# A change to a kernel

A Trainium2 kernel in raw Bass. Each change is traced through the code before it is run; then its result is given, and at the end why.

## The inputs

From the reference program:

~~~python
kernel_name = 'mk_conv_attn_hybrid_d2_conv_nhwc128_r4_942bb1'
~~~

The reference program's inputs, by name, type and shape:

~~~text
x: float32 [16, 56, 56, 32]
L0_conv_norm1_g: float32 [32]
L0_conv_norm1_b: float32 [32]
L0_conv_qkv_w: float32 [96, 32]
L0_conv_qkv_b: float32 [96]
L0_conv_out_w: float32 [32, 32]
L0_conv_out_b: float32 [32]
L0_conv_pe_table: float32 [4, 169]
L0_conv_norm2_g: float32 [32]
L0_conv_norm2_b: float32 [32]
L0_conv_mlp_w1: float32 [128, 32]
L0_conv_mlp_b1: float32 [128]
L0_conv_mlp_w2: float32 [32, 128]
L0_conv_mlp_b2: float32 [32]
L1_attn_Wq: float32 [32, 32]
L1_attn_bq: float32 [32]
L1_attn_Wk: float32 [32, 32]
L1_attn_bk: float32 [32]
L1_attn_Wv: float32 [32, 32]
L1_attn_bv: float32 [32]
L1_ffn_gate_w: float32 [16, 32]
L1_ffn_gate_b: float32 [16]
L1_ffn_weight1: float32 [16, 33, 128]
L1_ffn_weight2: float32 [16, 129, 32]
~~~

## The kernel

This version passes the check below. Parts that the changes do not touch are left out, as marked.

~~~python
from contextlib import ExitStack
import numpy as np
import concourse.bass as bass
from concourse import mybir
F32 = mybir.dt.float32
F16 = mybir.dt.float16
ALU = mybir.AluOpType
ACT = mybir.ActivationFunctionType
AX_X = mybir.AxisListType.X
B, H, W, C = 16, 56, 56, 32
S = H * W
WS, SHIFT, NH = 7, 3, 4
HD = C // NH
HIDDEN = 4 * C
L = WS * WS
GB = 4
G = B // GB
NC = H // WS
CT = WS * W
NU = W // WS // 2
HALO = H + SHIFT
SP = W // 2
PI = S // SP
T = 128
NT = -(-S // T)
TL = S - (NT - 1) * T
KN = 448
NK = S // KN
QC = 4 * T
NQ = -(-S // QC)
E, TOP, EH = 16, 8, 128
DEPTH = 4
LAG = 2
PB = 8
NEG = -3.0e38
VS_REP, VS_FOLD, VS_BV = 1, 5, 6
VS_GN = VS_BV + 2 + 2 * G
VS_STAGE0 = VS_GN + 2
CONST = {}
# ... lines 40 to 44 left out
NCONST = _at
# ... lines 46 to 48 left out
    def put(name, value):
        at, w = CONST[name]
        c[:, at:at + w] = value
# ... lines 52 to 72 left out
def conv_attention_moe(nc, a, cst_d, out):
    ctx = ExitStack()
    with ctx:
        ctx.enter_context(nc.allow_non_contiguous_dma("small weights, token rows"))
        def sb(name, shape, dt=F32):
            return ctx.enter_context(nc.sbuf_tensor(name, shape, dt))
        def sem(name):
            return ctx.enter_context(nc.semaphore(name))
        xa_d = nc.dram_tensor("xa_scratch", (B * C, S), F32, kind="Internal").ap()
        res_d = nc.dram_tensor("res_scratch", (B * C, S), F32, kind="Internal").ap()
# ... lines 83 to 111 left out
        ARENA = 21600
        arena = sb("arena", [128, ARENA])
        at = [0]
        def carve(n, parts=128):
            v = arena[0:parts, at[0]:at[0] + n]
            at[0] += n
            assert at[0] <= ARENA
            return v
# ... lines 120 to 139 left out
        xa = carve(CT)
        rt = carve(CT)
        at[0] = 0
        xr = carve(S, 96)
        q2 = [carve(S // 2).bitcast(F16) for _ in range(2)]
        k2 = [carve(S // 2).bitcast(F16) for _ in range(2)]
        hi = carve(KN).bitcast(F16).rearrange("p (i n) -> p i n", i=2)
        pk = carve(DEPTH * 2 * QC).rearrange("p (i n) -> p i n", i=DEPTH)
        vf = [carve(NT * C).rearrange("p (t n) -> p t n", t=NT) for _ in range(2)]
        ua = carve(QC)
        res = [carve(NT * C).rearrange("p (t c) -> p t c", t=NT) for _ in range(2)]
        mxp = carve(4 * 8).rearrange("p (t n) -> p t n", t=4)
        mq = carve(8)
        rden = carve(8)
        oa = carve(2 * 4 * C).rearrange("p (i t c) -> p i t c", i=2, t=4)
        lnc = carve(NT * C).rearrange("p (t c) -> p t c", t=NT)
        lnq = carve(NT * C).rearrange("p (t c) -> p t c", t=NT)
        lnv = carve(5 * NT).rearrange("p (i t) -> p i t", i=5)
# ... lines 158 to 173 left out
        ps = ctx.enter_context(nc.psum_tensor("ps", [128, 8, 512], F32))
        def cv(name, parts=128, at_=0):
            o, w = CONST[name]
            return cst[at_:at_ + parts, o:o + w]
# ... lines 178 to 197 left out
        att = {n: sem("attn_" + n) for n in (
            "load", "prod", "hi", "vprod", "vcopy", "score1", "mxp", "maxall", "mrow", "mcopy", "score2", "exp",
            "av", "acopy", "out", "rden", "o", "tok", "ln", "ss", "xf", "ring")}
# ... lines 201 to 204 left out
        VB_, PT_, XB, YB, ZB = 2, 3, 5, 6, 7
        x_d = a["x"].rearrange("b h w c -> b (h w) c")
        out_d = out.rearrange("b h w c -> b (h w) c")
        def col(v):
            return v.rearrange("(n o) -> n o", o=1)
        def image(g, row, rows):
            return ximg[:, bass.ds(g * HALO + row, rows), :]
        def tile_rows(t):
            return T if t < NT - 1 else TL
        def chunk_tiles(c):
            return range(4 * c, min(4 * c + 4, NT))
        def chunk_cols(c):
            return min(QC, S - QC * c)
        steps2 = []
        for c in range(NQ - 1):
            for t in range(0, NT - 1, 2):
                steps2.append((c, [(t, 0), (t + 1, QC)], [(T, 0, 2, QC)]))
            steps2.append((c, [(NT - 1, 0)], [(TL, 0, 1, QC)]))
        per = QC // TL
        steps2.append((NQ - 1, [(t, TL * t) for t in range(2 * per)], [(T, 0, 2, QC)]))
        steps2.append((NQ - 1, [(t, TL * (t - 2 * per)) for t in range(2 * per, NT)], [(T, 0, 1, QC), (TL, 1, 1, TL)]))
        NSTEP = len(steps2)
        assert NT == 3 * per + 1 and NSTEP % DEPTH == 0
        first_of = [[x[0] for x in steps2].index(c) for c in range(NQ)]
        last_of = [first_of[c + 1] - 1 for c in range(NQ - 1)] + [NSTEP - 1]
        def sums_at(x):
            y = x - LAG
            k = (y + (NSTEP if y < 0 else 0)) - first_of[steps2[y][0]]
            if k == NT // 2:
                return [y]
            return [y - 1, y] if k % 2 else []
        summed_at = [x + LAG for x in last_of]
        out_at = [x + LAG + 1 for x in last_of]
        over_at = [x + LAG + 2 for x in last_of]
        def chunks_at(when, x):
            return [(c, 0) for c in range(NQ) if when[c] == x] + [(c, 1) for c in range(NQ) if when[c] == x + NSTEP]
        NV = -(-NT // 7)
        FP = NK * NT
        lead = [("proj", n) for n in range(2 * NK)] + [("value", n) for n in range(NV)] + \
               [("max", k) for k in range(NK * 4)]
        jobs = [("max", k) for k in range(NK * 4, FP)] + lead
        NJ = len(jobs)
        def jobs_until(x):
            return min(NJ, NJ * (x + 1) // (NSTEP - 3))
        def jobs_at(x, last):
            part = range(jobs_until(x - 1) if x else 0, jobs_until(x))
            return [(j, *jobs[j]) for j in part if not (last and j >= FP - 28)]
        turn_at = {}
        for c in range(1, NQ):
            need = min(NK * 4 * (c + 1), FP) - 28
            turn_at[min(x for x in range(NSTEP) if jobs_until(x) >= need) + 1] = c
        turn_at[min(x for x in range(NSTEP) if jobs_until(x) >= NJ) + 1] = NQ
        assert all(x <= (first_of + [NSTEP])[c] - 1 for x, c in turn_at.items()) and len(turn_at) == NQ
        LN_AT = 8
        NX = -(-NT // 4)
        weights = 5 + 2 + 9 * GB + 1 + 12 + 2 + PB
        @block.sync
        def _(sp):
            sp.dma_start(cst[:, :], cst_d).then_inc(s_cst, 16)
            count = [0]
            def load(dst, src):
                sp.dma_start(dst, src).then_inc(s_w, 16)
                count[0] += 1
            def load_input(g):
                if g:
                    sp.wait_ge(s_xorder, g)
                sp.dma_start(xin.rearrange("p b n c -> p b (n c)"), x_d[GB * g:GB * (g + 1)].rearrange("b (p n) c -> p b (n c)", p=PI))\
                  .then_inc(s_xin, 16)
# ... lines 273 to 313 left out
            def load_image(b):
                if isinstance(b, int):
                    xa_i, res_i = xa_b[b], res_b[b]
                else:
                    xa_i, res_i = (v[bass.ds(b, 1)].rearrange("o p n -> (o p) n") for v in (xa_b, res_b))
                sp.dma_start(xr[0:C, :], xa_i).then_inc(att["load"], 16)
                sp.dma_start(xr[2 * C:3 * C, :], res_i).then_inc(att["load"], 16)
# ... lines 321 to 337 left out
        def _(pool):
# ... lines 339 to 347 left out
            def subtract(v, u):
                i = u % 2
                pool.wait_ge(conv["max"], v + 1)
                s3 = sc[0:113, i, :].rearrange("p (m k) -> p m k", k=L)
                pool.tensor_tensor(s3, s3, mx[0:113, i, :].rearrange("p (m o) -> p m o", o=1)
                                   .broadcast_to([113, GB * NH, L]), ALU.subtract).then_inc(conv["sub"], 1)
            def probabilities(v, u):
                i = u % 2
                pool.wait_ge(conv["rsum"], v + 1)
                pool.tensor_tensor(pr[0:113, i, :].rearrange("p (m k) -> p m k", k=64)[:, :, 0:L],
                                   ex[0:113, i, :].rearrange("p (m k) -> p m k", k=L),
                                   mx[0:113, 2 + i, :].rearrange("p (m o) -> p m o", o=1)
                                   .broadcast_to([113, GB * NH, L]), ALU.mult).then_inc(conv["prob"], 1)
            def residual(n):
                pool.wait_ge(ln[2]["norm"], n + 1)
                if not (isinstance(n, int) and n == 0):
                    pool.wait_ge(conv["stored"], n * 32)
                pool.tensor_tensor(rt[:, :], t1[:, :], xa[:, :], ALU.add).then_inc(conv["rt"], 1)
            def chunk(it, post=True, pre=True):
                for u in range(NU):
                    v = it * NU + u
                    if u + 1 < NU or pre:
                        probabilities(v + 1, u + 1)
                    if u == 0 and post:
                        residual(it - 2)
                    if u + 2 < NU or pre:
                        subtract(v + 2, u + 2)
# ... lines 375 to 386 left out
            def slot(b):
                return 0 if isinstance(b, int) and b == B - 1 else b + 1
            def tokens(b, p, c):
                k, rows = len(chunk_tiles(c)), tile_rows(4 * c)
                i = (NQ * p + c) % 2
                pool.wait_ge(att["o"], b * NQ + c + 1)
                pool.tensor_tensor(tok[0:rows, bass.ds(slot(b), 1), 4 * c:4 * c + k, :].rearrange("p o t c -> p (o t) c"),
                                   oa[0:rows, i, 0:k, :], res[p][0:rows, 4 * c:4 * c + k, :], ALU.add)\
                    .then_inc(att["tok"], 1)
            def normalize_slot(b):
                k = 0 if isinstance(b, int) and b == B else b
                pool.wait_ge(att["ln"], b * 5 + 5)
                pool.tensor_tensor(lnv[:, 4, :], lnv[:, 3, :], half[:, :], ALU.pow).then_inc(s_pow, 1)
                pool.wait_ge(s_pow, b + 1)
                pool.tensor_tensor(xf[:, :, bass.ds(k, 1), :].rearrange("p t o c -> p (t o) c"), lnc[:, :, :],
                                   lnv[:, 4, :].rearrange("p (t o) -> p t o", o=1).broadcast_to([128, NT, C]),
                                   ALU.mult).then_inc(att["xf"], 1)
            def image_steps(b, p, first=False):
                for x in range(NSTEP):
                    for c, late in chunks_at(out_at, x):
                        if not (late and first):
                            tokens(b - late, (p + late) % 2, c)
                    if x == LN_AT + 12:
                        normalize_slot(b)
# ... lines 411 to 421 left out
        def _(act):
# ... lines 423 to 431 left out
            for g in range(G):
                act.wait_ge(s_xin, 16 * (g + 1))
                if g >= 2:
                    act.wait_ge(s_xt, NK * (g - 1))
                act.activation(xin2[:, g % 2], xin.rearrange("p b n c -> p n b c"), ACT.Copy).then_inc(s_xorder, 1)
            act.wait_ge(s_vec, VS_GN)
            act.activation(gn[:, :, 2], gn[:, :, 1], ACT.Sqrt, bias=cv("eps")[:, 0:1]).then_inc(s_gsd, 1)
            def square(n, k, bank, bias=None):
                act.wait_ge(ln[k]["center"], n + 1)
                if bias is None:
                    act.activation(sq[:, :], ps[:, bank, 0:CT], ACT.Square).then_inc(ln[k]["square"], 1)
                else:
                    act.activation(sq[:, :], ps[:, bank, 0:CT], ACT.Square, bias=bias).then_inc(ln[k]["square"], 1)
            def root(n, k):
                act.wait_ge(ln[k]["var"], n + 1)
                act.activation(sd[:, k, :], ps[:, ZB, 0:CT], ACT.Sqrt, bias=cv("eps")[:, 0:1]).then_inc(ln[k]["std"], 1)
            def exponentials(v, u):
                act.wait_ge(conv["sub"], v + 1)
                act.activation(ex[0:113, u % 2, :], sc[0:113, u % 2, :], ACT.Exp).then_inc(conv["exp"], 1)
            def probs_a(v, u):
                act.wait_ge(conv["ptrans"], 2 * v + 1)
                act.activation(pt[:, u % 2, 0:4 * 113].rearrange("p (n q) -> p n q", q=113),
                               ps[:, PT_, :].rearrange("p (n q) -> p n q", q=128)[:, :, 0:113], ACT.Copy)\
                   .then_inc(conv["pcopy_a"], 1)
            def weighted_copy(v, u):
                act.wait_ge(conv["av"], v + 1)
                at_ = 4 * C * 2 + 2 * L * (u % 2)
                act.activation(oc[:, :].rearrange("p (r w c) -> p w r c", r=WS, c=WS)[:, 2 * u:2 * u + 2],
                               ps[:, VB_, at_:at_ + 2 * L].rearrange("p (w r c) -> p w r c", r=WS, c=WS), ACT.Copy)\
                   .then_inc(conv["oc"], 1)
            def queries(n):
                act.wait_ge(conv["qz"], n * 2 + 1)
                for j in range(GB):
                    act.activation(qz[:, j, :], ps[:, YB, 0:CT], ACT.Identity, bias=bv[:, BQM + j:BQM + j + 1],
                                   scale=bv[:, SQM + j:SQM + j + 1])
            def keys(n):
                act.wait_ge(conv["qz"], n * 2 + 2)
                for h in range(NH):
                    last = act.activation(kz[:, h, :], ps[:, ZB, 0:CT], ACT.Identity, bias=bv[:, BKH + h:BKH + h + 1],
                                          scale=cv("head4")[:, h:h + 1])
                last.then_inc(conv["kz"], 1)
            def gelu(n, j):
                act.wait_ge(conv["hid"], n * GB + j + 1)
                act.activation(gh[:, j, :], ps[:, (XB, XB, XB, YB)[j], 0:CT], ACT.Gelu, bias=bv[:, B1:B1 + 1])\
                   .then_inc(conv["gelu"], 1)
# ... lines 477 to 527 left out
            root(G * NC - 1, 1)
            for j in range(GB):
                gelu(G * NC - 1, j)
            square(G * NC - 1, 2, YB)
            root(G * NC - 1, 2)
            def split_or_copy(b, kind, n, j):
                bank = 4 + j % 2
                if kind == "proj":
                    act.wait_ge(att["prod"], b * (2 * NK) + n + 1)
                    act.activation(hi[0:96, n % 2, :], ps[0:96, bank, 0:KN], ACT.Copy).then_inc(att["hi"], 1)
                elif kind == "value":
                    p = par(b)
                    act.wait_ge(att["vprod"], b * NV + n + 1)
                    k = min(7, NT - 7 * n)
                    if n == NV - 1:
                        k -= 1
                        act.activation(vf[p][0:TL, NT - 1, :], ps[0:TL, bank, 2 * C * k:2 * C * k + C], ACT.Copy)
                    src = ps[:, bank, 0:2 * C * k].rearrange("p (t n) -> p t n", n=2 * C)
                    act.activation(vf[p][:, 7 * n:7 * n + k, :], src[:, :, 0:C], ACT.Copy).then_inc(att["vcopy"], 1)
            def max_row(b, p, c):
                n = chunk_cols(c)
                act.wait_ge(att["mrow"], b * NQ + c + 1)
                act.activation(q2[p][96:97, QC * c:QC * c + n], ps[96:97, 7, 0:n], ACT.Copy).then_inc(att["mcopy"], 1)
            def sums_copy(b, c):
                n = chunk_cols(c)
                act.wait_ge(att["av"], b * NSTEP + last_of[c] + 1)
                act.activation(ua[:, 0:n], ps[:, 6, 0:n], ACT.Copy).then_inc(att["acopy"], 1)
            def image_steps(b, p, first=False, last=False):
                par_of[0] = p
                for x in range(NSTEP):
                    act.wait_ge(att["score2"], b * NSTEP + x + 1)
                    if x >= DEPTH or not first:
                        act.wait_ge(att["av"], b * NSTEP + x - DEPTH + 1)
                    for rows, bank, k, n in steps2[x][2]:
                        e = act.activation(
                            pk[0:rows, x % DEPTH, QC * bank:QC * (bank + k)].rearrange("p (k n) -> p k n", k=k)[:, :, 0:n],
                            ps[0:rows, 2 * (x % 2) + bank:2 * (x % 2) + bank + k, 0:n], ACT.Exp, scale=float(C) ** -0.5)
                    e.then_inc(att["exp"], 1)
                    for j, kind, n in jobs_at(x, last):
                        if kind != "max":
                            split_or_copy(b + 1, kind, n, j + NJ * p)
                    if x in turn_at and not (last and turn_at[x] == NQ):
                        if turn_at[x] == NQ:
                            max_row(b + 1, 1 - p, 0)
                        else:
                            max_row(b, p, turn_at[x])
                    for c, late in chunks_at(summed_at, x):
                        if not (late and first):
                            sums_copy(b - late, c)
            par_of = [1]
            def par(b):
                return 1 - par_of[0]
# ... lines 580 to 591 left out
            for h in range(B // PB):
                for gg in range(2):
# ... lines 594 to 597 left out
                    for n in range(NK):
                        act.wait_ge(moe["logit"], NK * (2 * h + gg) + n + 1)
                        act.activation(lg[64 * gg:64 * gg + 64, KN * n:KN * n + KN], ps[64 * gg:64 * gg + 64, 7, 0:KN],
                                       ACT.Identity, bias=gateb[64 * gg:64 * gg + 64, 0:1]).then_inc(moe["logitc"], 1)
                act.wait_ge(moe["top"], 2 * h + 2)
                act.activation(pe_[:, :], lg[:, :], ACT.Exp, bias=st[:, 0:1], accum_out=st[:, 1:2]).then_inc(moe["exp"], 1)
                for n in range(1, NX, 2):
                    act.wait_ge(moe["mt"], NX * h + n + 1)
# ... lines 606 to 611 left out
        def _(dve):
            steps = [0]
            def step(ins, wait=True):
                steps[0] += 1
                ins.then_inc(s_vec, 1)
                if wait:
                    dve.wait_ge(s_vec, steps[0])
            def bcast(v, n):
                return v.rearrange("p (o c) -> p o c", o=1).broadcast_to([v.shape[0], n, v.shape[1]])
# ... lines 621 to 633 left out
            def mask(name, n):
                return cv(name).rearrange("p (j o) -> p j o", o=1).broadcast_to([128, GB, n])
# ... lines 636 to 687 left out
            def place(n):
                return n // NC, n % NC
            def group_norm(n):
                g, c = place(n)
                mean = gn[:, bass.ds(g, 1), 0]
                rstd = gn[:, bass.ds(g, 1), 3]
                xg3 = xg[:, :].rearrange("p (r c) -> p r c", c=W)
                src = image(g, c * WS, WS)
                dve.tensor_scalar(xg3[:, :, SHIFT:W], src[:, :, 0:W - SHIFT], mean, rstd, ALU.subtract, ALU.mult)
                dve.tensor_scalar(xg3[:, :, 0:SHIFT], src[:, :, W - SHIFT:W], mean, rstd, ALU.subtract, ALU.mult)\
                   .then_inc(conv["xg"], 1)
            def bias_and_max(v, u):
                i = u % 2
                dve.wait_ge(conv["score"], v + 1)
                dve.tensor_tensor(sc[0:113, i, :].rearrange("p (b j n) -> p b j n", b=2, j=2),
                                  ps[0:113, 0:2, 0:2 * NH * L].rearrange("p b (j n) -> p b j n", j=2),
                                  relb[0:113, :, :].rearrange("p (b j h) k -> p b j (h k)", b=1, j=1)
                                  .broadcast_to([113, 2, 2, NH * L]), ALU.add).then_inc(conv["bias"], 1)
                dve.wait_ge(conv["bias"], v + 1)
                dve.tensor_reduce(mx[0:113, i, :], sc[0:113, i, :].rearrange("p (m k) -> p m k", k=L), AX_X, ALU.max)\
                   .then_inc(conv["max"], 1)
            def sums(v, u):
                i = u % 2
                dve.wait_ge(conv["exp"], v + 1)
                dve.tensor_reduce(mx[0:113, 2 + i, :], ex[0:113, i, :].rearrange("p (m k) -> p m k", k=L), AX_X, ALU.add)\
                   .then_inc(conv["sum"], 1)
                dve.wait_ge(conv["sum"], v + 1)
                dve.reciprocal(mx[0:113, 2 + i, :], mx[0:113, 2 + i, :]).then_inc(conv["rsum"], 1)
            def probs_b(v, u):
                dve.wait_ge(conv["ptrans"], 2 * v + 2)
                dve.tensor_copy(pt[:, u % 2, 4 * 113:8 * 113].rearrange("p (n q) -> p n q", q=113),
                                ps[:, PT_ + 1, :].rearrange("p (n q) -> p n q", q=128)[:, :, 0:113])\
                   .then_inc(conv["pcopy_b"], 1)
            def values_copy(v, u):
                dve.wait_ge(conv["vprod"], v + 1)
                dve.tensor_tensor(vs[0:113, u % 2, :].rearrange("p (m a c) -> p m a c", a=2, c=C),
                                  ps[0:113, VB_, 0:2 * GB * C].rearrange("p (m a c) -> p m a c", a=1, c=C)
                                  .broadcast_to([113, 2 * GB, 2, C]),
                                  cv("vhead", 113).rearrange("p (m a c) -> p m a c", m=1, a=2)
                                  .broadcast_to([113, 2 * GB, 2, C]), ALU.mult).then_inc(conv["vcopy"], 1)
            def normalize(n, k, bank, dst):
                dve.wait_ge(ln[k]["std"], n + 1)
                dve.reciprocal(rs[:, k, :], sd[:, k, :]).then_inc(ln[k]["rstd"], 1)
# ... lines 731 to 733 left out
                    def rows(v):
                        return v.rearrange("p (r w c) -> p r w c", r=WS, c=WS)
# ... lines 736 to 742 left out
            def attention_norm(n):
                if not (isinstance(n, int) and n == 0):
                    dve.wait_ge(conv["stored"], n * 32)
                normalize(n, 2, YB, xa[:, :])
            def skip_connection(n):
                g, c = place(n)
                if not (isinstance(n, int) and n == 0):
                    dve.wait_ge(conv["rt"], n)
                dve.wait_ge(conv["y"], n + 1)
                dve.scalar_tensor_tensor(t1[:, :], ps[:, ZB, 0:CT], pv[:, M2B:M2B + 1],
                                         image(g, c * WS + SHIFT, WS).rearrange("p r c -> p (r c)"), ALU.add, ALU.add)\
                   .then_inc(conv["t1"], 1)
# ... lines 755 to 805 left out
            dve.memset(xr[32:33, :], 1.0)
            for p in range(2):
                dve.memset(vf[p][:, NT - 1, :], 0.0)
                last = dve.memset(k2[p][96:97, :], 1.0)
            last.then_inc(s_clear2, 1)
            def consume(b, p, kind, n, j, done):
                bank = 4 + j % 2
                if kind == "proj":
                    dst, m = (q2[p], "lo_q") if n < NK else (k2[p], "lo_k")
                    cols = slice(KN * (n % NK), KN * (n % NK) + KN)
                    dve.wait_ge(att["hi"], b * (2 * NK) + n + 1)
                    dve.scalar_tensor_tensor(dst[0:96, cols], hi[0:96, n % 2, :], cv(m, 96), ps[0:96, bank, 0:KN],
                                             ALU.mult, ALU.add).then_inc(att["ring"], 1)
                elif kind == "value":
                    dve.wait_ge(att["vcopy"], b * NV + n + 1)
                    k = min(7, NT - 7 * n)
                    if n == NV - 1:
                        k -= 1
                        dve.tensor_copy(res[p][0:TL, NT - 1, :], ps[0:TL, bank, 2 * C * k + C:2 * C * (k + 1)])
                    dve.tensor_copy(res[p][:, 7 * n:7 * n + k, :],
                                    ps[:, bank, 0:2 * C * k].rearrange("p (t n) -> p t n", n=2 * C)[:, :, C:2 * C])\
                       .then_inc(att["ring"], 1)
                else:
                    t, m = n // NK, n % NK
                    c = t // 4
                    rows, i = tile_rows(t), t % 4
                    dve.wait_ge(att["score1"], b * FP + n + 1)
                    dve.tensor_reduce(mxp[0:rows, i, m:m + 1], ps[0:rows, bank, 0:KN], AX_X, ALU.max)\
                       .then_inc(att["ring"], 1)
                    if m == NK - 1:
                        dve.wait_ge(att["ring"], done)
                        at_ = 4 * ((NQ * p + c) % 2) + i
                        dve.tensor_reduce(mq[0:rows, at_:at_ + 1], mxp[0:rows, i, 0:NK], AX_X, ALU.max)\
                           .then_inc(att["maxall"], 1)
            def weighted(b, p, c):
                k, rows = len(chunk_tiles(c)), tile_rows(4 * c)
                i = (NQ * p + c) % 2
                o4 = ps[0:rows, 6, 0:(C + 1) * k].rearrange("p (t n) -> p t n", n=C + 1)
                dve.wait_ge(att["out"], b * NQ + c + 1)
                if not (isinstance(b, int) and b == 0 and c < 2):
                    dve.wait_ge(att["tok"], b * NQ + c - 1)
                dve.reciprocal(rden[0:rows, 0:k], o4[:, :, C]).then_inc(att["rden"], 1)
                dve.wait_ge(att["rden"], b * NQ + c + 1)
                rd = rden[0:rows, 0:k].rearrange("p (t o) -> p t o", o=1).broadcast_to([rows, k, C])
                dve.tensor_tensor(oa[0:rows, i, 0:k, :], o4[:, :, 0:C], rd, ALU.mult).then_inc(att["o"], 1)
            def center_slot(b, part):
                k = 0 if isinstance(b, int) and b == B else b
                tb = tok[:, bass.ds(k, 1), :, :].rearrange("p o t c -> p (o t) c")
                if part == 0:
                    if not (isinstance(b, int) and b == 0):
                        dve.wait_ge(att["tok"], b * NQ)
                        dve.wait_ge(att["xf"], b)
                    dve.tensor_reduce(lnv[:, 0, :], tb, AX_X, ALU.add).then_inc(att["ln"], 1)
                elif part == 1:
                    dve.wait_ge(att["ln"], b * 5 + 1)
                    dve.tensor_scalar(lnv[:, 1, :], lnv[:, 0, :], 1.0 / C, None, ALU.mult).then_inc(att["ln"], 1)
                elif part == 2:
                    dve.wait_ge(att["ln"], b * 5 + 2)
                    dve.tensor_tensor(lnc[:, :, :], tb, lnv[:, 1, :].rearrange("p (t o) -> p t o", o=1)
                                      .broadcast_to([128, NT, C]), ALU.subtract).then_inc(att["ln"], 1)
                elif part == 3:
                    dve.wait_ge(att["ln"], b * 5 + 3)
                    dve.tensor_tensor(lnq[:, :, :], lnc[:, :, :], lnc[:, :, :], ALU.mult).then_inc(att["ln"], 1)
                elif part == 4:
                    dve.wait_ge(att["ln"], b * 5 + 4)
                    dve.tensor_reduce(lnv[:, 2, :], lnq[:, :, :], AX_X, ALU.add).then_inc(att["ss"], 1)
                else:
                    dve.wait_ge(att["ss"], b + 1)
                    dve.tensor_scalar(lnv[:, 3, :], lnv[:, 2, :], 1.0 / C, 1e-5, ALU.mult, ALU.add)\
                       .then_inc(att["ln"], 1)
            def image_steps(b, p, first=False, last=False):
                for x in range(NSTEP):
                    for c, late in chunks_at(over_at, x):
                        if not (late and first):
                            weighted(b - late, (p + late) % 2, c)
                    for j, kind, n in jobs_at(x, last):
                        ahead = j >= FP - 28
                        consume(b + 1 if ahead else b, 1 - p if ahead else p, kind, n, j + NJ * p,
                                b * NJ + len(lead) + j + 1)
                    if LN_AT <= x < LN_AT + 12 and (x - LN_AT) % 2 == 0:
                        center_slot(b, (x - LN_AT) // 2)
            for j, (kind, n) in enumerate(lead):
                consume(0, 0, kind, n, j, j + 1)
            image_steps(0, 0, first=True)
            with dve.Fori(0, B // 2 - 1) as i:
# ... lines 891 to 902 left out
            def mwait(ins):
                mstep[0] += 1
                ins.then_inc(moe["mk"], 1)
                dve.wait_ge(moe["mk"], mstep[0])
            for h in range(B // PB):
                for gg in range(2):
                    for n in range(0, NX, 2):
                        dve.wait_ge(moe["xft"], NX * (2 * h + gg) + n + 1)
                        dve.tensor_copy(xft[:, QC * n:QC * n + chunk_cols(n)], ps[:, n, 0:chunk_cols(n)])\
                           .then_inc(moe["xftc_v"], 1)
                dve.wait_ge(moe["logitc"], 2 * NK * (h + 1))
                dve.max(m8[:, :], lg[:, :]).then_inc(moe["top"], 1)
                dve.wait_ge(moe["top"], 2 * h + 1)
                dve.tensor_scalar(st[:, 0:1], m8[:, 0:1], -1.0, None, ALU.mult).then_inc(moe["top"], 1)
                mwait(dve.match_replace(mk[:, :], m8[:, :], lg[:, :], NEG))
                mwait(dve.tensor_tensor(mk[:, :], lg[:, :], mk[:, :], ALU.not_equal))
                dve.wait_ge(moe["exp"], h + 1)
                mwait(dve.reciprocal(st[:, 2:3], st[:, 1:2]))
                mwait(dve.scalar_tensor_tensor(mk[:, :], pe_[:, :], st[:, 2:3], mk[:, :], ALU.mult, ALU.mult))
# ... lines 922 to 946 left out
        def _(pe):
            def ident(n):
                return cv("ident", n)[:, 0:n]
# ... lines 950 to 962 left out
            pe.matmul(ps[:, 4, 3:4], wp[:, 256:384], bv[:, BV:BV + 1], start=True, stop=False)
            pe.matmul(ps[:, 4, 3:4], cv("center"), pv[:, OB:OB + 1], start=False, stop=True).then_inc(s_wb, 1)
            pe.wait_ge(s_vec, VS_BV + 1)
            for g in range(G):
                pe.wait_ge(s_xorder, g + 1)
                for n in range(NK):
                    if g:
                        pe.wait_ge(s_xe, NK * (g - 1) + n + 1)
                    for j in range(4):
                        k = 4 * n + j
# ... lines 973 to 976 left out
            def variance(n, k):
                pe.wait_ge(ln[k]["square"], n + 1)
                pe.matmul(ps[:, ZB, 0:CT], cv("mean"), sq[:, :], start=True, stop=True).then_inc(ln[k]["var"], 1)
            def scores(v, u):
                if not (isinstance(v, int) and v == 0):
                    pe.wait_ge(conv["bias"], v)
                for hf in range(2):
                    w = slice(L * (2 * u + hf), L * (2 * u + hf + 1))
                    for j in range(GB):
                        last = pe.matmul(ps[64 * hf:64 * hf + L, j // 2, NH * L * (j % 2):NH * L * (j % 2 + 1)],
                                         qz[:, j, w], kz[:, :, w], start=True, stop=True)
                last.then_inc(conv["score"], 1)
            def values(v, u, p):
                if not (isinstance(v, int) and v < 2):
                    pe.wait_ge(conv["oc"], v - 1)
                elif v == 1:
                    pe.wait_ge(conv["vcopy"], 1)
                for hf in range(2):
                    w = slice(L * (2 * u + hf), L * (2 * u + hf + 1))
                    for hh in range(2):
                        last = pe.matmul(ps[64 * hh:64 * hh + L, VB_, 128 * hf:128 * hf + 128], xn[:, p, w],
                                         wp[:, 384:512], start=True, stop=True)
                last.then_inc(conv["vprod"], 1)
            def transposes(v, u):
                i = u % 2
                pe.wait_ge(conv["prob"], v + 1)
                for k in range(2):
                    if not (isinstance(v, int) and v == 0):
                        pe.wait_ge(conv[("pcopy_a", "pcopy_b")[k]], v)
                    for n in range(4):
                        m = 4 * k + n
                        last = pe.transpose(ps[:, PT_ + k, 128 * n:128 * n + 113], pr[0:113, i, 128 * m:128 * m + 128],
                                            ident(113))
                    last.then_inc(conv["ptrans"], 1)
# ... lines 1011 to 1025 left out
            def out_projection(n):
                pe.wait_ge(conv["oc"], n * NU + NU)
                pe.matmul(ps[:, XB, 0:CT], wp[:, 256:384], oc[:, :], start=True, stop=True).then_inc(ln[1]["center"], 1)
            def hidden(n, j):
                pe.wait_ge(ln[1]["norm"], n + 1)
                if j in (1, 2):
                    pe.wait_ge(conv["gelu"], n * GB + j)
                pe.matmul(ps[:, (XB, XB, XB, YB)[j], 0:CT], w1f[:, j, :], xn2[:, :], start=True, stop=True)\
                  .then_inc(conv["hid"], 1)
            def mlp_out(n):
                for j in range(GB):
                    pe.wait_ge(conv["gelu"], n * GB + j + 1)
                    last = pe.matmul(ps[C * j:C * (j + 1), ZB, 0:CT], w2t[:, :], gh[:, j, :], start=True, stop=True)
                last.then_inc(conv["y"], 1)
            def center_window(n):
                pe.wait_ge(conv["xg"], n + 1)
                pe.matmul(ps[:, YB, 0:CT], cv("center"), xg[:, :], start=True, stop=True).then_inc(ln[0]["center"], 1)
            def center_sum(n):
                pe.wait_ge(conv["t1"], n + 1)
                pe.matmul(ps[:, YB, 0:CT], cv("center"), t1[:, :], start=True, stop=True).then_inc(ln[2]["center"], 1)
            def project(n, p):
                pe.wait_ge(ln[0]["norm"], n + 1)
                pe.matmul(ps[:, YB, 0:CT], wp[:, 0:128], xn[:, p, :], start=True, stop=True).then_inc(conv["qz"], 1)
                pe.matmul(ps[:, ZB, 0:CT], wp[:, 128:256], xn[:, p, :], start=True, stop=True).then_inc(conv["qz"], 1)
# ... lines 1050 to 1123 left out
                hidden(n, j)
            mlp_out(n)
            center_sum(n)
            variance(n, 2)
            pe.wait_ge(ln[2]["norm"], G * NC)
            def produce(b, p, kind, n, j, done):
                bank = 4 + j % 2
                if not (isinstance(done, int) and done <= 0):
                    pe.wait_ge(att["ring"], done)
                if kind == "proj":
                    if n == 0:
                        pe.wait_ge(att["load"], b * 32 + 32)
                    w = wqr if n < NK else wkr
                    pe.matmul(ps[0:96, bank, 0:KN], w[:, :, :].rearrange("p r c -> p (r c)"),
                              xr[:, KN * (n % NK):KN * (n % NK) + KN], start=True, stop=True).then_inc(att["prod"], 1)
                elif kind == "value":
                    for t in range(7 * n, min(7 * n + 7, NT)):
                        rows = tile_rows(t)
                        last = pe.matmul(ps[0:rows, bank, 2 * C * (t % 7):2 * C * (t % 7 + 1)], xr[:, T * t:T * t + rows],
                                         wva[:, :], start=True, stop=True)
                    last.then_inc(att["vprod"], 1)
                else:
                    t, m = n // NK, n % NK
                    rows = tile_rows(t)
                    pe.matmul(ps[0:rows, bank, 0:KN], q2[p][0:96, T * t:T * t + rows], k2[p][0:96, KN * m:KN * m + KN],
                              start=True, stop=True).then_inc(att["score1"], 1)
            def max_row(b, p, c):
                pe.wait_ge(att["maxall"], b * NT + chunk_tiles(c)[-1] + 1)
                if not (isinstance(b, int) and b == 0 and c == 0):
                    pe.wait_ge(att["mcopy"], b * NQ + c)
                for t in chunk_tiles(c):
                    rows, i = tile_rows(t), t % 4
                    at_ = 4 * ((NQ * p + c) % 2) + i
                    last = pe.matmul(ps[96:97, 7, T * i:T * i + rows], mq[:, at_:at_ + 1], cv("negident")[:, 0:rows],
                                     start=True, stop=True)
                last.then_inc(att["mrow"], 1)
            def second_pass(b, p, x):
                c, tiles, _ = steps2[x]
                n = chunk_cols(c)
                if x == first_of[c]:
                    pe.wait_ge(att["mcopy"], b * NQ + c + 1)
                if not (isinstance(b, int) and b == 0 and x < 2):
                    pe.wait_ge(att["exp"], b * NSTEP + x - 1)
                for t, at_ in tiles:
                    rows = tile_rows(t)
                    last = pe.matmul(ps[0:rows, 2 * (x % 2) + at_ // QC, at_ % QC:at_ % QC + n],
                                     k2[p][0:97, T * t:T * t + rows], q2[p][0:97, QC * c:QC * c + n], start=True, stop=True)
                    if t == tiles[-1][0]:
                        last.then_inc(att["score2"], 1)
                    yield t
            def key_sums(b, p, x):
                c, tiles, _ = steps2[x]
                n = chunk_cols(c)
                pe.wait_ge(att["exp"], b * NSTEP + x + 1)
                if x == first_of[c] and not (isinstance(b, int) and b == 0 and c == 0):
                    pe.wait_ge(att["o"], b * NQ + c)
                for t, at_ in tiles:
                    parts = 4 if t == NT - 1 and n == QC else 1
                    w = n // parts
                    for h in range(parts):
                        g = h if parts > 1 else t % 4
                        last = pe.matmul(ps[C * g:C * (g + 1), 6, w * h:w * h + w], vf[p][:, t, :],
                                         pk[:, x % DEPTH, at_ + w * h:at_ + w * h + w],
                                         start=(t < 4), stop=(t >= NT - 4), skip_group_check=True)
                last.then_inc(att["av"], 1)
            def out_values(b, c):
                pe.wait_ge(att["acopy"], b * NQ + c + 1)
                for q in chunk_tiles(c):
                    rows, i = tile_rows(q), q % 4
                    last = pe.matmul(ps[0:rows, 6, (C + 1) * i:(C + 1) * (i + 1)], ua[:, T * i:T * i + rows], wvo[:, :],
                                     start=True, stop=True)
                last.then_inc(att["out"], 1)
            def step_rest(b, p, x, first=False):
                for c, late in chunks_at(out_at, x):
                    if not (late and first):
                        out_values(b - late, c)
                for y in sums_at(x):
                    if y >= 0:
                        key_sums(b, p, y)
                    elif not first:
                        key_sums(b - 1, 1 - p, y + NSTEP)
            def image_steps(b, p, first=False, last=False):
                for x in range(NSTEP):
                    scores = second_pass(b, p, x)
                    next(scores)
                    for j, kind, n in jobs_at(x, last):
                        ahead = j >= FP - 28
                        produce(b + 1 if ahead else b, 1 - p if ahead else p, kind, n, j + NJ * p,
                                b * NJ + len(lead) + j - 1)
                        next(scores, None)
                    for _ in scores:
                        pass
                    if x in turn_at and not (last and turn_at[x] == NQ):
                        if turn_at[x] == NQ:
                            max_row(b + 1, 1 - p, 0)
                        else:
                            max_row(b, p, turn_at[x])
                    step_rest(b, p, x, first)
            pe.wait_ge(s_clear2, 1)
            for j, (kind, n) in enumerate(lead):
                produce(0, 0, kind, n, j, j - 1)
            max_row(0, 0, 0)
            image_steps(0, 0, first=True)
            with pe.Fori(0, B // 2 - 1) as i:
                image_steps(i * 2 + 1, 1)
                image_steps(i * 2 + 2, 0)
            image_steps(B - 1, 1, last=True)
# ... lines 1231 to 1238 left out
            for h in range(B // PB):
                for gg in range(2):
# ... lines 1241 to 1243 left out
                    for n in range(NX):
                        if gg:
                            pe.wait_ge(moe["xftc_v"], 4 * g)
                            pe.wait_ge(moe["xftc_a"], 3 * g)
                            pe.wait_ge(moe["logitc"], NK * g)
                        for t in chunk_tiles(n):
                            rows = tile_rows(t)
# ... lines 1251 to 1255 left out
                    for n in range(NK):
                        pe.wait_ge(moe["logitc"], NK * g + n)
                        pe.matmul(ps[64 * gg:64 * gg + 64, 7, 0:KN], wgate[:, :, :].rearrange("p j e -> p (j e)"),
                                  xft[:, KN * n:KN * n + KN], start=True, stop=True).then_inc(moe["logit"], 1)
                pe.wait_ge(moe["mk"], 4 * (h + 1))
                for n in range(NX):
# ... lines 1262 to 1267 left out
                pe.wait_ge(moe["mtc_a"], 3 * (h + 1))
                pe.wait_ge(moe["logitc"], 2 * NK * (h + 1))
                for gg in range(2):
                    g = 2 * h + gg
# ... lines 1272 to 1296 left out
_INS = ["x", "L0_conv_norm1_g", "L0_conv_norm1_b", "L0_conv_qkv_w", "L0_conv_qkv_b", "L0_conv_out_w", "L0_conv_out_b",
# ... lines 1298 to 1300 left out
def kernel(**inputs):
# ... lines 1302 to 1305 left out
    for name in _INS:
        v = np.ascontiguousarray(inputs[name])
        arrays[f"in_{name}"] = v
        args[name] = nc.dram_tensor(f"in_{name}", v.shape, mybir.dt.from_np(v.dtype), kind="ExternalInput").ap()
    arrays["constants"] = shape_constants()
    cst = nc.dram_tensor("constants", (128, NCONST), F32, kind="ExternalInput").ap()
    out = nc.dram_tensor("result", (B, H, W, C), F32, kind="ExternalOutput").ap()
# ... lines 1313 to 1316 left out
~~~

## The check

Each version is built for the chip and then run in the instruction-level simulator with its race detector on. The run must end, and the outputs must be finite and agree with the reference within bounds. A version can fail by a data race, a semaphore race, a deadlock, NaN or inf, wrong values, a read of memory that it has not written, or a refusal by the build. The simulator fills memory that was never written with NaN and refuses most reads of bytes that still belong to an earlier tile.

## Change 1, to the kernel above

~~~diff
--- before.py
+++ after.py
@@ -224,6 +224,15 @@
         steps2.append((NQ - 1, [(t, TL * t) for t in range(2 * per)], [(T, 0, 2, QC)]))
         steps2.append((NQ - 1, [(t, TL * (t - 2 * per)) for t in range(2 * per, NT)], [(T, 0, 1, QC), (TL, 1, 1, TL)]))
         NSTEP = len(steps2)
+        SB = 3
+        units, NUNIT = [], 0
+        for c, tiles, blocks in steps2:
+            units.append([])
+            for rows, bank, k, n in blocks:
+                for m in range(bank, bank + k):
+                    units[-1].append((NUNIT, m, rows, chunk_cols(c) if c < NQ - 1 else n,
+                                      [(t, at_) for t, at_ in tiles if at_ // QC == m]))
+                    NUNIT += 1
         assert NT == 3 * per + 1 and NSTEP % DEPTH == 0
         first_of = [[x[0] for x in steps2].index(c) for c in range(NQ)]
         last_of = [first_of[c + 1] - 1 for c in range(NQ - 1)] + [NSTEP - 1]
@@ -240,18 +249,29 @@
             return [(c, 0) for c in range(NQ) if when[c] == x] + [(c, 1) for c in range(NQ) if when[c] == x + NSTEP]
         NV = -(-NT // 7)
         FP = NK * NT
+        EARLY = 14
         lead = [("proj", n) for n in range(2 * NK)] + [("value", n) for n in range(NV)] + \
                [("max", k) for k in range(NK * 4)]
-        jobs = [("max", k) for k in range(NK * 4, FP)] + lead
+        jobs = [(0, "max", k) for k in range(NK * 4, FP)]
+        fresh = [x for x in lead if x[0] != "max"]
+        for i, x in enumerate(fresh):
+            jobs.insert(EARLY + (NK * (NT - 4) - EARLY) * i // len(fresh) + i, (1, *x))
+        jobs += [(1, "max", k) for k in range(NK * 4)]
         NJ = len(jobs)
         def jobs_until(x):
             return min(NJ, NJ * (x + 1) // (NSTEP - 3))
         def jobs_at(x, last):
             part = range(jobs_until(x - 1) if x else 0, jobs_until(x))
-            return [(j, *jobs[j]) for j in part if not (last and j >= FP - 28)]
+            if last:
+                return [(sum(1 - y[0] for y in jobs[:j]), *jobs[j]) for j in part if not jobs[j][0]]
+            return [(j, *jobs[j]) for j in part]
+        JB = (4, 5, 3)
+        def turn(j, total, banks=3):
+            m = j % banks
+            return m, (j - banks + 1 if j >= banks else total - (total - 1 - m) % banks - total)
         turn_at = {}
         for c in range(1, NQ):
-            need = min(NK * 4 * (c + 1), FP) - 28
+            need = jobs.index((0, "max", min(NK * 4 * (c + 1), FP) - 1)) + 1
             turn_at[min(x for x in range(NSTEP) if jobs_until(x) >= need) + 1] = c
         turn_at[min(x for x in range(NSTEP) if jobs_until(x) >= NJ) + 1] = NQ
         assert all(x <= (first_of + [NSTEP])[c] - 1 for x, c in turn_at.items()) and len(turn_at) == NQ
@@ -531,7 +551,7 @@
             square(G * NC - 1, 2, YB)
             root(G * NC - 1, 2)
             def split_or_copy(b, kind, n, j):
-                bank = 4 + j % 2
+                bank = JB[j % 3]
                 if kind == "proj":
                     act.wait_ge(att["prod"], b * (2 * NK) + n + 1)
                     act.activation(hi[0:96, n % 2, :], ps[0:96, bank, 0:KN], ACT.Copy).then_inc(att["hi"], 1)
@@ -555,17 +575,15 @@
             def image_steps(b, p, first=False, last=False):
                 par_of[0] = p
                 for x in range(NSTEP):
-                    act.wait_ge(att["score2"], b * NSTEP + x + 1)
                     if x >= DEPTH or not first:
                         act.wait_ge(att["av"], b * NSTEP + x - DEPTH + 1)
-                    for rows, bank, k, n in steps2[x][2]:
-                        e = act.activation(
-                            pk[0:rows, x % DEPTH, QC * bank:QC * (bank + k)].rearrange("p (k n) -> p k n", k=k)[:, :, 0:n],
-                            ps[0:rows, 2 * (x % 2) + bank:2 * (x % 2) + bank + k, 0:n], ACT.Exp, scale=float(C) ** -0.5)
-                    e.then_inc(att["exp"], 1)
-                    for j, kind, n in jobs_at(x, last):
+                    for w, m, rows, n, _ in units[x]:
+                        act.wait_ge(att["score2"], b * NUNIT + w + 1)
+                        act.activation(pk[0:rows, x % DEPTH, QC * m:QC * m + n], ps[0:rows, w % SB, 0:n], ACT.Exp,
+                                       scale=float(C) ** -0.5).then_inc(att["exp"], 1)
+                    for j, ahead, kind, n in jobs_at(x, last):
                         if kind != "max":
-                            split_or_copy(b + 1, kind, n, j + NJ * p)
+                            split_or_copy(b + ahead, kind, n, j)
                     if x in turn_at and not (last and turn_at[x] == NQ):
                         if turn_at[x] == NQ:
                             max_row(b + 1, 1 - p, 0)
@@ -809,7 +827,7 @@
                 last = dve.memset(k2[p][96:97, :], 1.0)
             last.then_inc(s_clear2, 1)
             def consume(b, p, kind, n, j, done):
-                bank = 4 + j % 2
+                bank = JB[j % 3]
                 if kind == "proj":
                     dst, m = (q2[p], "lo_q") if n < NK else (k2[p], "lo_k")
                     cols = slice(KN * (n % NK), KN * (n % NK) + KN)
@@ -878,10 +896,8 @@
                     for c, late in chunks_at(over_at, x):
                         if not (late and first):
                             weighted(b - late, (p + late) % 2, c)
-                    for j, kind, n in jobs_at(x, last):
-                        ahead = j >= FP - 28
-                        consume(b + 1 if ahead else b, 1 - p if ahead else p, kind, n, j + NJ * p,
-                                b * NJ + len(lead) + j + 1)
+                    for j, ahead, kind, n in jobs_at(x, last):
+                        consume(b + ahead, (p + ahead) % 2, kind, n, j, b * NJ + len(lead) + j + 1)
                     if LN_AT <= x < LN_AT + 12 and (x - LN_AT) % 2 == 0:
                         center_slot(b, (x - LN_AT) // 2)
             for j, (kind, n) in enumerate(lead):
@@ -1127,7 +1143,7 @@
             variance(n, 2)
             pe.wait_ge(ln[2]["norm"], G * NC)
             def produce(b, p, kind, n, j, done):
-                bank = 4 + j % 2
+                bank = JB[j % 3]
                 if not (isinstance(done, int) and done <= 0):
                     pe.wait_ge(att["ring"], done)
                 if kind == "proj":
@@ -1162,19 +1178,22 @@
                 n = chunk_cols(c)
                 if x == first_of[c]:
                     pe.wait_ge(att["mcopy"], b * NQ + c + 1)
-                if not (isinstance(b, int) and b == 0 and x < 2):
-                    pe.wait_ge(att["exp"], b * NSTEP + x - 1)
-                for t, at_ in tiles:
-                    rows = tile_rows(t)
-                    last = pe.matmul(ps[0:rows, 2 * (x % 2) + at_ // QC, at_ % QC:at_ % QC + n],
-                                     k2[p][0:97, T * t:T * t + rows], q2[p][0:97, QC * c:QC * c + n], start=True, stop=True)
-                    if t == tiles[-1][0]:
-                        last.then_inc(att["score2"], 1)
-                    yield t
+                for w, m, rows, n, mine in units[x]:
+                    bank, done = turn(w, NUNIT, SB)
+                    if not (isinstance(b, int) and b == 0 and done <= 0):
+                        pe.wait_ge(att["exp"], b * NUNIT + done)
+                    for t, at_ in mine:
+                        rows = tile_rows(t)
+                        last = pe.matmul(ps[0:rows, bank, at_ % QC:at_ % QC + chunk_cols(c)],
+                                         k2[p][0:97, T * t:T * t + rows], q2[p][0:97, QC * c:QC * c + chunk_cols(c)],
+                                         start=True, stop=True)
+                        if t == mine[-1][0]:
+                            last.then_inc(att["score2"], 1)
+                        yield t
             def key_sums(b, p, x):
                 c, tiles, _ = steps2[x]
                 n = chunk_cols(c)
-                pe.wait_ge(att["exp"], b * NSTEP + x + 1)
+                pe.wait_ge(att["exp"], b * NUNIT + units[x][-1][0] + 1)
                 if x == first_of[c] and not (isinstance(b, int) and b == 0 and c == 0):
                     pe.wait_ge(att["o"], b * NQ + c)
                 for t, at_ in tiles:
@@ -1206,10 +1225,9 @@
                 for x in range(NSTEP):
                     scores = second_pass(b, p, x)
                     next(scores)
-                    for j, kind, n in jobs_at(x, last):
-                        ahead = j >= FP - 28
-                        produce(b + 1 if ahead else b, 1 - p if ahead else p, kind, n, j + NJ * p,
-                                b * NJ + len(lead) + j - 1)
+                    for j, ahead, kind, n in jobs_at(x, last):
+                        done = turn(j, len(lead) if isinstance(b, int) and b == 0 else NJ)[1]
+                        produce(b + ahead, (p + ahead) % 2, kind, n, j, b * NJ + len(lead) + done)
                         next(scores, None)
                     for _ in scores:
                         pass
@@ -1221,7 +1239,7 @@
                     step_rest(b, p, x, first)
             pe.wait_ge(s_clear2, 1)
             for j, (kind, n) in enumerate(lead):
-                produce(0, 0, kind, n, j, j - 1)
+                produce(0, 0, kind, n, j, j - 2)
             max_row(0, 0, 0)
             image_steps(0, 0, first=True)
             with pe.Fori(0, B // 2 - 1) as i:
~~~

### Trace

1. The hunks, in order.
 - Setup after `steps2`: new `SB = 3`, `units`, `NUNIT`, which give each score bank its own unit.
 - Job list: `EARLY = 14`, `fresh`, a reordered `jobs` with an `ahead` flag, new `jobs_at`, `JB = (4, 5, 3)`, `turn`, and a new `need` for `turn_at`.
 - ACT `split_or_copy`: bank `JB[j % 3]`.
 - ACT `image_steps`: one Exp per unit from bank `w % SB`; `score2` and `exp` count units.
 - DVE `consume` and its caller: bank `JB[j % 3]`, `ring` indices unchanged in form.
 - PE `produce`: bank `JB[j % 3]`.
 - PE `second_pass` and `key_sums`: `score2` and `exp` in units.
 - PE `image_steps`: `ring` waits from `turn`; the lead loop passes `j - 2` in place of `j - 1`.

2. Sizes. S = 3136, NT = 25, TL = 64, NK = 7, NQ = 7, and NSTEP = 6*13 + 2 = 80. Chunks 0 to 5 give 25 units each. Steps 78 and 79 give two each, so NUNIT = 154. The last unit (step 79, m = 1) has rows 64, n = 64 and tile 24 at offset 512, matching its matmul of 64 columns. The unit with m = 0 in step 79 takes tiles 16 to 23, which fill 512 columns. Every Exp input is thus written by its own unit's matmuls.

3. Do the score banks turn over safely across images? For w >= 3, `turn` gives done = w - 2, so unit w - 3 of the same bank has been read. For w = 0, 1, 2 it gives 0, -2, -1. The previous users of banks 0, 1, 2 are units 153, 151, 152, needing counts 154, 152, 153 of the earlier image, which agree. The line `pe.wait_ge(att["exp"], b * NUNIT + done)` closes it.

4. `key_sums` waits for `units[x][-1][0] + 1` exps, the last unit of step x. ACT's Exps on one FIFO queue increment in that order. The reuse of `pk` still rests on `att["av"], b * NSTEP + x - DEPTH + 1`, which precedes the Exps of the step. Nothing opens there.

5. Job list. 147 current maxima plus 18 fresh plus 28 leading maxima give NJ = 193. Insert positions run from 14 to 14 + 125 + 17 = 156. The `turn_at` needs for c = 1 to 6 are 30, 62, 94, 126, 158, 165. With `NJ * (x + 1) // 77`, the turns fall at 12, 25, 38, 51, 64, 66, and at 77 for NQ. The limits `first_of[c] - 1` are 12, 25, 38, 51, 64, 77, and 79, so the assertion holds with no slack for the first five. All seven keys differ.

6. Job banks across the lead and images. The lead has 46 jobs. For image 0, `turn(j, 46)` gives 0, -2, -1 for j = 0, 1, 2. The last lead users of the three slots are 45, 43, 44, needing `ring` 46, 44, 45, as computed. With total 193 the residues are the same. In the last image j is renumbered identically on PE and DVE, so banks agree. Bank 3 left the score rotation, since scores now use 0 to 2; the accesses to `ps` are consistent.

7. Are early fresh writes harmful to the other-parity `q2`, `k2`, `vf`, `res`? The first fresh job is at position 14, around step 5. The late key sums of the preceding image finish by step 1, and late `tokens` run at step 2. Value jobs come much later still. The reader of `q2`/`k2` for the preceding image, the scores, ended with that image. No clash shows on the printed lines.

8. The number of jobs in flight went from two to three. Which buffers besides PSUM were sized for two? `mxp` and `mq` are written by DVE. But `hi` is `carve(KN).bitcast(F16).rearrange("p (i n) -> p i n", i=2)`, two slots, indexed `hi[0:96, n % 2, :]`, written by ACT and read by DVE.

9. What orders ACT's write of slot n % 2 after DVE's read for n - 2? In `split_or_copy`, the sole wait for a proj job is `act.wait_ge(att["prod"], b * (2 * NK) + n + 1)`. The producing matmul waits `att["ring"]` at `done`. Before the change the lead passed `j - 1`, so prod of job n implied that jobs 0 to n - 2 were consumed, exactly the protection that `hi` needs. Now it passes `j - 2`, which implies only jobs 0 to n - 3.

10. By hand through the lead, where proj jobs are adjacent (j = n).
 - n = 0: bank 4, no wait; ACT writes hi slot 0; DVE reads slot 0 and increments `ring` to 1.
 - n = 1: bank 5, slot 1.
 - n = 2: `produce(0, 0, "proj", 2, 2, 0)`; `done <= 0` skips the wait altogether. The matmul goes to bank 3 and increments `prod` to 3. ACT then writes `hi[0:96, 0, :]`, with nothing saying that DVE's `scalar_tensor_tensor` for n = 0 has read that slot.
 - n = 3: done = 1, so job 0 is consumed, but slot 1 still belongs to job 1.
 - n = 13: done = 11, so jobs 0 to 10 are consumed; slot 1 was last read by job 11, which is not covered.

11. Could another chain close this? PE, ACT and DVE meet here only through `prod`, `hi` and `ring`. ACT waits on no `ring` value in the printed function, and DVE's wait on `hi` runs the other way. The Trainium skill's architecture page says that engines run in parallel and synchronize only through semaphores. ACT's calling lines for the lead are left out and the diff does not alter them; no printed wait supplies the missing order.

12. Does the same hole exist inside the images? Fresh proj jobs lie about eight positions apart, so job j's wait on j - 3 covers the proj before it. The race sits in the lead only, but that runs on every execution. The value path has no such two-slot staging: its destinations are whole tiles.

13. Weighing. Bank turns, counts and build assertions agree, and no wait cycle appears. The remaining fault is the write-after-read on `hi`: ACT's copy for proj n against DVE's read for proj n - 2, first at n = 2. Lack of order does not depend on timing, so the race detector can be expected to report it before values are compared. A data race is forecast.

Verdict before the run: it fails with a data race (chance of passing: 5 in 100).

### Result

The version failed with a data race.

~~~text
RaceCondition: Single-core race (core 0)
WRITE(arena) without proper synchronization with prior op READ(arena) which is DVE instruction #1172, but this WRITE is only synchronized with DVE instructions through #1171.
Prior Instruction I-4896 : DVE TensorScalarPtr wait:S[attn_hi]>=1 out=[dt.float16@arena_set+6272:[[43200, 96], [1, 448]]] in=[dt.float16@arena_set+18816:[[43200, 96], [1, 448]], dt.float32@cst_set+720:[[731, 96], [1, 1]], dt.float32@ps_set+2048:[[4096, 96], [1, 448]]] op0=AluOpType.mult reverse0=False op1=AluOpType.add reverse1=False apply_transpose=False is_tensor_scalar_addr=False is_scalar_tensor_tensor=True is_tensor_tensor_scan=False negate_second_output=False  update:S[attn_ring]++1
Current Instruction I-1155 : ACT Activation wait:S[attn_prod]>=3 out=[dt.float16@arena_set+18816:[[43200, 96], [1, 448]]] in=[dt.float32@ps_set+1536:[[4096, 96], [1, 448]], 0, 1, 0] func=ActivationFunctionType.Copy  update:S[attn_hi]++1
~~~

## Trying a fix

Steps 8 to 10 found this fault: I-1155, ACT's copy for proj 2 (`attn_prod` >= 3), overwrites `hi` slot 0 at 18816 without order after I-4896, DVE's read for proj 0 (`attn_hi` >= 1). The PE lead's `j - 2` removed the order; proj jobs need `j - 1`.

~~~diff
--- before.py
+++ after.py
@@ -1240,5 +1240,5 @@
             pe.wait_ge(s_clear2, 1)
             for j, (kind, n) in enumerate(lead):
-                produce(0, 0, kind, n, j, j - 2)
+                produce(0, 0, kind, n, j, j - 1 if kind == "proj" else j - 2)
             max_row(0, 0, 0)
             image_steps(0, 0, first=True)
~~~

For lead proj n the matmul waits for `ring` n - 1, so DVE has read `hi` for n - 2 before `prod` releases ACT. Value and max jobs keep three banks; inside images proj jobs lie at least eight positions apart, so their wait suffices. No space or count changes, and DVE can supply each awaited `ring` value. The remaining risk is a fault hidden behind this one, perhaps through unprinted waits in the image load or the tail. Chance of passing: 85 in 100.

The patched version failed with a data race.

~~~text
RaceCondition: Single-core race (core 0)
WRITE(arena) without proper synchronization with prior op READ(arena) which is DVE instruction #1423, but this WRITE is only synchronized with DVE instructions through #1422.
Prior Instruction I-5397 : DVE TensorReduce wait:S[attn_ring]>=211 out=[dt.float32@arena_set+17696:[[21600, 64], [1, 1]]] in=[dt.float32@arena_set+17664:[[21600, 64], [1, 7]]] op=AluOpType.max axis=AxisListType.X  update:S[attn_maxall]++1
Current Instruction I-5399 : DVE TensorReduce wait:S[attn_score1]>=176 out=[dt.float32@arena_set+17664:[[21600, 128], [1, 1]]] in=[dt.float32@ps_set+2048:[[4096, 128], [1, 448]]] op=AluOpType.max axis=AxisListType.X  update:S[attn_ring]++1
~~~

### A second try, on top of the first

The `hi` race is gone; a fault that it hid now shows. I-5397 waits for `attn_ring` >= 211 = 46 + 164 + 1: job 164 of image 0, n = 174, tile 24, whose final maximum reads seven `mxp` columns at 17664. I-5399 waits for `attn_score1` >= 176: job 165, image 1, n = 0, writing that address. Both tiles have `t % 4` equal to 0. Nothing orders the write after the read; the preceding wait on `ring` covers only DVE through #1422. The change's `jobs +=` line made them neighbours; formerly proj and value jobs stood between. The repair waits for the previous image's `maxall` total, `b * NT`, at n = 0. Within an image a slot returns four tiles later. `mq` changes halves at the boundary, so it needs no such wait.

~~~diff
--- before.py
+++ after.py
@@ -849,4 +849,6 @@
                     rows, i = tile_rows(t), t % 4
                     dve.wait_ge(att["score1"], b * FP + n + 1)
+                    if n == 0 and not (isinstance(b, int) and b == 0):
+                        dve.wait_ge(att["maxall"], b * NT)
                     dve.tensor_reduce(mxp[0:rows, i, m:m + 1], ps[0:rows, bank, 0:KN], AX_X, ALU.max)\
                        .then_inc(att["ring"], 1)
~~~

Each image raises `maxall` 25 times, and the last of these precedes the next image's n = 0 in DVE's own program, so the wait can be met. It orders every later write of the slot after the read. The caller passes `b + ahead`, which matches the total in the loop too. No space or increment changes. A further hidden fault in the loop, last image or unprinted tail remains the main risk. Chance of passing: 83 in 100.

The patched version passed the check.

The run confirms that both reported races are gone and that no printed or unprinted line fails the check; it was not run on a chip. The patch cures both faults. In the lead, 12 of the 14 proj jobs (n = 2 to 13) give up the third job in flight, while the rotation over three banks stays; n = 0 and 1 have no `ring` wait either way. A `ring` wait in ACT before its copy into `hi` could mend that race instead. The second run reported no race on `hi`; the `maxall` wait was not tested without the lead's `j - 1`.

## Why change 1 failed

Two rules decide the case. A two-slot buffer needs its reader for n - 2 done before the write for n. The lead's `j - 1` gave ACT that order through `ring` and `prod`.

The second rule concerns `mxp`. The checker does not take DVE's program order alone as order between a read and a later write of the same bytes; a wait, or a chain of waits through another engine, must cover the read or a later DVE compute instruction, or an explicit drain must stand between the two. Before the change, 18 proj and value jobs lay between tile 24 and the next image's tile 0. The matmul of the later maximum waited for `ring` increments that DVE made after the read, and DVE waited for that matmul.

The skill's architecture page says that engines run in parallel and that unsynced access to the same memory is a real hazard. A chip could therefore let ACT overwrite `hi` before DVE reads it (not run). For the second race, within one engine, the runs show only the checker's refusal.

The trace in hindsight. The forecast of a data race was right, and steps 9 and 10 decided it. The first message names the pair at n = 2, with the banks that step 10 implies: ACT reads bank 3 (1536/512) and DVE reads bank 4 (2048/512).

One wording in step 10 is false. It says "n = 0: bank 4, no wait", but `produce` waits for `att["load"]` to reach 32 at n = 0; only the `ring` wait is skipped. This does not affect the finding.

The trace missed the second fault. Step 8 passes over `mxp` because DVE writes it, and step 13 calls `hi` "the remaining fault", which is false, since the one on `mxp` remained too. Step 5 gives the new job order, but no step asks which tiles now meet at the image boundary. The first try's forecast placed the remaining risk in unprinted waits, yet the next fault stood in printed lines.

The counts 80, 154, 193 and the turns 12, 25, 38, 51, 64, 66, 77 recount correctly. Step 11 rested partly on the left-out ACT lead calls; the first message confirms that they add no order there.

To carry over. When a change lets one more job be in flight by loosening a ring wait, check every staging buffer indexed by job modulo the old depth, such as `hi`, and not only the PSUM banks that the change rotates. When it also reorders the jobs, check which jobs become neighbours at each boundary, and whether they share a slot, as in `mxp`, even on one engine.
